# A change to a kernel

A Trainium2 kernel in raw Bass. Each change is traced through the code before it is run; then its result is given, and at the end why.

## The inputs

From the reference program:

~~~python
kernel_name = 'mk_conv_attn_hybrid_d4_conv_nhwc768_r4_7e69f8'
~~~

The reference program's inputs, by name, type and shape:

~~~text
x: float32 [8, 16, 16, 192]
L0_conv_qkv_w: float32 [192, 576]
L0_conv_qkv_b: float32 [576]
L0_conv_proj_w: float32 [192, 192]
L0_conv_proj_b: float32 [192]
L0_conv_rel_pos_h: float32 [27, 16]
L0_conv_rel_pos_w: float32 [27, 16]
L0_conv_norm1_w: float32 [192]
L0_conv_norm1_b: float32 [192]
L0_conv_norm2_w: float32 [192]
L0_conv_norm2_b: float32 [192]
L0_conv_fc1_w: float32 [192, 768]
L0_conv_fc1_b: float32 [768]
L0_conv_fc2_w: float32 [768, 192]
L0_conv_fc2_b: float32 [192]
L1_conv_w_qkv: float32 [192, 576]
L1_conv_b_qkv: float32 [576]
L1_conv_w_proj: float32 [192, 192]
L1_conv_b_proj: float32 [192]
L1_conv_rel_pos_h: float32 [63, 16]
L1_conv_rel_pos_w: float32 [63, 16]
L2_attn_W_kqv: float32 [192, 576]
L2_attn_b_kqv: float32 [576]
L2_attn_W_proj: float32 [192, 192]
L2_attn_b_proj: float32 [192]
L2_ffn_router_w: float32 [8, 192]
L2_ffn_w1: float32 [8, 512, 192]
L2_ffn_w2: float32 [8, 192, 512]
L3_attn_w_qkv: float32 [192, 576]
L3_attn_w_out: float32 [192, 192]
L3_attn_b_out: float32 [192]
L3_ffn_w_router: float32 [4, 192]
L3_ffn_gamma1: float32 [192]
L3_ffn_beta1: float32 [192]
L3_ffn_w1: float32 [1344, 192]
L3_ffn_b1: float32 [1344]
L3_ffn_w2: float32 [384, 960]
L3_ffn_b2: float32 [384]
~~~

## The kernel

This version passes the check below. Parts that the changes do not touch are left out, as marked.

~~~python
from contextlib import ExitStack
import numpy as np
import concourse.bass as bass
from concourse import mybir
F32 = mybir.dt.float32
BF16 = mybir.dt.bfloat16
ALU = mybir.AluOpType
ACT = mybir.ActivationFunctionType
AX = mybir.AxisListType
B, HH, WW, D = 8, 16, 16, 192
NTOK = HH * WW
HEADS, HD = 12, 16
QUADS, QH = 3, 4
IMGS = 2
TURNS = B // IMGS
T = IMGS * NTOK
TT = T // 128
CH = 96
WS = 14
# ... lines 20 to 23 left out
BLOCK = NPAD // 2
EB = 2 * WS
MLP = 4 * D
NM = MLP // 128
E2, I2 = 8, 512
EARLY = 5
E3 = 4
CAP = NTOK // 2
SEGS = [(0, 24), (24, 48), (48, 96), (96, 192)]
MASKED = -1e30
VW = 2 * HD
WL = 2 * QUADS * 128 + D
class Attn:
    def __init__(self, name, scale, rel=0, pad=False, causal=False):
        self.name, self.scale, self.rel, self.pad, self.causal = name, scale, rel, pad, causal
        kinds = ("pads", "full") if pad else ("full",)
        self.units = [(kind, 2 * s + k) for s in range(QUADS) for kind in kinds for k in range(2)]
        self.per = 2 * len(kinds)
        self.lag = 5 if pad else 3
L0 = Attn("l0", HD ** -0.5, rel=WS, pad=True)
L1 = Attn("l1", HD ** -0.5, rel=HH)
L2 = Attn("l2", HD ** -0.5, causal=True)
L3 = Attn("l3", D ** -0.5)
L4 = Attn("l4", HD ** -0.5)
# ... lines 48 to 58 stand in the diff
WITH_B2_HIDDEN = "SchShTShcWhScTScSVTScSVScV"
WITH_B2_NEXT = "ScnSnTSncWnScTScSVTScSVScV"
class Signals:
    def __init__(self, nc, ctx, loop, names, per):
        self.sem = {n: ctx.enter_context(nc.semaphore(f"{loop}_{n}")) for n in names}
        self.per = {n: per.get(n, 1) for n in names}
        self.made = dict.fromkeys(names, 0)
class Port:
    def __init__(self, signals):
        self.s = signals
        self.seen = dict.fromkeys(signals.sem, 0)
        self.base = dict(self.seen)
        self.stage(0, 0)
        self.starting = True
    def stage(self, turn, coming=None, rounds=0, looping=False):
        self.turn, self.coming, self.rounds, self.looping = turn, coming, rounds, looping
        self.starting = False
        self.seen["dve_step"] = 0
    def next(self, name, n=1):
        self.seen[name] += n
        return self.s.sem[name], self.rounds * self.s.per[name] + self.seen[name]
    def passed(self, name, n):
        self.seen[name] += n
    def mark(self):
        self.base = dict(self.seen)
    def behind(self, name, n):
        return self.base[name] + n > self.seen[name]
# ... lines 86 to 96 left out
NAMES = ["dve_step", "var_ready", "rstd_ready", "gvar_ready", "grstd_ready", "rows_ready", "turned", "xt_ready",
         "xt0_ready", "xt1_ready", "q01_mm", "q2k0_mm", "k12_mm", "v_mm", "q01_ready", "q2k0_ready", "k12_ready",
         "v_ready", "rel_mm", "rel_ready", "strips_ready", "packed", "n_var", "n_rstd", "n_rows", "n_turned", "n_xt0",
         "n_xt1", "sc_mm", "max_done", "neg_mm", "shift_done", "st_mm", "exp_done", "pv_mm", "at_ready", "back_mm",
         "div_done", "proj_mm", "fc1_mm", "h_ready", "fc2_mm", "stat_ready", "stat_mm", "gate_mm", "gate_in",
         "gate_exp", "turn_end", "waited"]
NAMES_B = ["dve_step", "pool_step", "var_ready", "rstd_ready", "rows_ready", "y_normed", "y_ready", "xg_ready", "turned", "xt_ready",
           "q01_mm", "q2k0_mm", "k12_mm", "v_mm", "q01_ready", "q2k0_ready", "k12_ready", "v_ready",
           "n_var", "n_rstd", "n_rows", "n_turned", "n_xt", "n_q01_mm", "n_q2k0_mm", "n_k12_mm", "n_v_mm", "n_q01_ready",
           "n_q2k0_ready", "n_k12_ready", "n_v_ready", "sc_mm", "max_done", "neg_mm", "shift_done", "st_mm", "exp_done",
           "pv_mm", "at_ready", "back_mm", "div_done", "proj_mm", "ffn2_mm", "fc1_mm", "h_ready", "gate_mm", "gate_in",
           "gate_exp", "choice_in", "choice_mm", "side_free", "turn_end", "waited"]
def play(plan, attend, **sides):
    at = dict.fromkeys("STVW", 0)
    for piece in plan:
# ... lines 112 to 114 left out
        elif sides[piece] is not None:
            next(sides[piece], None)
def start_a(q, run, jobs):
# ... lines 118 to 120 left out
    run(q, L0, 0, START_A, n=first(q, 1))
def round_a(q, run, jobs, more):
    first, a1, a2, a3 = jobs
    run(q, L0, 1, WITH_A1_L0, c=a1(q, 0))
    run(q, L1, 0, WITH_A1_L1, c=a1(q, 1))
    run(q, L1, 1, WITH_A2, c=a2(q, 0))
    run(q, L2, 0, WITH_A2, c=a2(q, 1))
    run(q, L2, 1, WITH_A3_L2, c=a3(q, 0), n=first(q, 0) if more else None)
    if more:
        run(q, L0, 0, WITH_A3_L0, c=a3(q, 1), n=first(q, 1))
# ... lines 131 to 135 left out
    for im in range(IMGS):
# ... lines 137 to 152 left out
def by_window(z, packed):
# ... lines 154 to 156 left out
    for hs, ws, at in parts:
        n = (hs.stop - hs.start) * (ws.stop - ws.start)
        if len(z.shape) == 2:
            out.append((z.rearrange("p (h w) -> p h w", h=HH)[:, hs, ws],
                        packed[:, at:at + n].rearrange("p (h w) -> p h w", h=hs.stop - hs.start)))
        else:
            out.append((z.rearrange("p s (h w) -> p s h w", h=HH)[:, :, hs, ws],
                        packed[:, :, at:at + n].rearrange("p s (h w) -> p s h w", h=hs.stop - hs.start)))
    return out
def program(nc, a, out, per):
    with ExitStack() as ctx:
# ... lines 168 to 176 left out
        xt = sb("xt", CH + 1, 2, T)
# ... lines 178 to 210 left out
        ties = sb("ties", 128, 2, NTOK)
# ... lines 212 to 223 left out
        hid2 = zone[:, 0:8 * T].rearrange("p (m t) -> p m t", m=8)
# ... lines 225 to 241 left out
        rw = sb("rw", 128, 2 * E2 * I2)
        n0, n1 = 2 * WS * 128, 2 * HH * 128
        relw = {"l0": rw[:, 0:n0].rearrange("p (a h n) -> p a h n", a=2, h=WS),
                "l1": rw[:, n0:n0 + n1].rearrange("p (a h n) -> p a h n", a=2, h=HH)}
        es = {"l0": rw[:, n0 + n1:n0 + n1 + NTOK], "l1": rw[:, n0 + n1 + NTOK:n0 + n1 + 2 * NTOK]}
        epad = sb("epad", 128, NPAD)
        moe1 = rw[0:CH, :].rearrange("p (c e i) -> p c e i", c=2, e=E2)
# ... lines 249 to 251 left out
        ffn1 = rw[0:CH + 1, 0:n2].rearrange("p (c n) -> p c n", c=2)
        ffn2 = rw[:, n2:n3].rearrange("p (m f n) -> p m f n", m=NM, f=2)
        ffn2a = rw[0:CH + 1, n3:n3 + 4 * D].rearrange("p (c f n) -> p c f n", c=2, f=2)
        cols = sb("cols", CH + 1, 2, 4)
        gb3 = sb("gb3", 128, 2, D)
        ident = sb("ident", 128, 128)
# ... lines 258 to 263 left out
        ps = ctx.enter_context(nc.psum_tensor("ps", [128, 8, 512], F32))
        ld_x, ld_x_rest, ld_qkv, ld_rel, ld_rest, ld_b, ld_moe, ld_late, ld_ffn = (
            sem(n) for n in ("ld_x", "ld_x_rest", "ld_qkv", "ld_rel", "ld_rest", "ld_b", "ld_moe", "ld_late",
                          "ld_ffn"))
# ... lines 268 to 271 left out
        sm = Signals(nc, ctx, "m", ["dve_step", "var_ready", "rstd_ready", "rows_ready", "turned", "xt0_ready",
# ... lines 273 to 275 left out
        loads_qkv = [(ident[:, :], a["ident"]), (cols[:, :, :], a["cols"]), (one16[:, :], a["one16"]), (wts["l0"], a["lw0"])]
        loads_rel = [(rw[:, 0:n0], a["relw0"]), (winrow[:, :], a["winrow"]), (es["l0"], a["es0"]), (epad[:, :], a["epad"]),
                     (kpad, a["kpad"]), (vpad[:, :, :], a["vpad"]), (tri[:, :], a["tri"])]
        loads_rest = [(fc1[:, :, :], a["fc1"]), (fc2[:, :, :], a["fc2"]), (fc2b[:, :], a["fc2b"]),
                      (ggrp[:, :], a["ggrp"]), (wts["l1"], a["lw1"]), (rw[:, n0:n0 + n1], a["relw1"]),
                      (es["l1"], a["es1"]), (wts["l2"], a["lw2"]), (rout[:, :, :], a["rout"]),
                      (wp[:, :, :, :], a["wp"])]
        loads_b = [(lw2[:, :, :, :], a["lwb"]), (gb3[:, :, :], a["gb3"]), (ties[:, :, :], a["ties"])]
# ... lines 284 to 293 left out
            for dst, src in loads_qkv:
                sp.dma_start(dst, src).then_inc(ld_qkv, 16)
            for dst, src in loads_rel:
                sp.dma_start(dst, src).then_inc(ld_rel, 16)
            for dst, src in loads_rest:
                sp.dma_start(dst, src).then_inc(ld_rest, 16)
            sp.dma_start(xall[:, TT:, :], tokens[:, TT:, :]).then_inc(ld_x_rest, 16)
            for dst, src in loads_b:
                sp.dma_start(dst, src).then_inc(ld_b, 16)
            sp.wait_ge(sa.sem["proj_mm"], (TURNS - 1) * 3 * IMGS + 2 * IMGS)
            sp.dma_start(moe1, a["moe1"]).then_inc(ld_moe, 16)
            sp.dma_start(moe2[:, 0:EARLY], a["moe2"][:, 0:EARLY]).then_inc(ld_moe, 16)
            sp.wait_ge(sa.sem["proj_mm"], TURNS * 3 * IMGS)
            sp.dma_start(moe2[:, EARLY:], a["moe2"][:, EARLY:]).then_inc(ld_late, 16)
            sp.wait_ge(sm.sem["turn_end"], TURNS)
            for dst, src in loads_ffn:
                sp.dma_start(dst, src).then_inc(ld_ffn, 16)
            with sp.Fori(0, TURNS) as t:
                sp.wait_ge(sbb.sem["turn_end"], (t + 1) * IMGS)
                sp.dma_start(out.rearrange("(t p) d -> p t d", p=128)[:, bass.ds(t * TT, TT), :],
                             turn_x(t)).then_inc(stored, 16)
            sp.wait_ge(stored, 16 * TURNS)
        @block.tensor
# ... lines 317 to 325 stand in the diff
                    for j in range(2):
                        r0 = 32 * (2 * (i % 2) + j)
                        r, rr = slice(r0, r0 + 32), slice(r0, r0 + 32)
                        if kind == "pads":
                            o = ps[:, j, 0:NPAD]
                            if at == 0:
                                last = mm(o, qb[r, im, s, 128:NTOK], kpad[r, s, :], True, False)
                            else:
                                last = mm(o, relt[rr, im, s, 128:NTOK], epad[rr, :], False, True)
                            continue
                        half = at // 2 if l.rel else at
                        hs = slice(half * 128, half * 128 + 128)
                        o = ps[:, j, half * NTOK:(half + 1) * NTOK]
                        if l.causal:
                            last = pe.matmul(ps[:, j, half * 128:half * 256 + 128], qb[r, im, s, hs],
                                             kb[r, im, s, 0:128 + 128 * half], start=False, stop=True,
                                             skip_group_check=True)
                        elif l.rel and at % 2:
                            last = mm(o, relt[rr, im, s, hs], es[l.name][rr, :], False, True)
                        else:
                            last = mm(o, qb[r, im, s, hs], kb[r, im, s, :], True, not l.rel)
                    return last
                def second_scores(unit, at):
                    kind, i = unit
                    s = i // 2
                    for j in range(2):
# ... lines 352 to 354 left out
                        if kind == "pads":
                            ks = slice(half * BLOCK, (half + 1) * BLOCK)
                            o = ps[0:BLOCK, 2 + j, half * EDGE:(half + 1) * EDGE]
                            if at % 2 == 0:
                                last = mm(o, kpad[r, s, ks], qm[r, s, INNER:], True, False)
                            else:
                                last = mm(o, epad[rr, ks], relt[rr, im, s, INNER:], False, True)
# ... lines 362 to 367 left out
                        elif l.rel and at % 2:
                            last = mm(o, es[l.name][rr, hs], relt[rr, im, s, :], False, True)
                        else:
                            last = mm(o, kb[r, im, s, hs], qm[r, s, :], True, not l.rel)
                    return last
                def masks(front, back):
                    wide = [128, 2, 128]
                    for j in range(2):
                        if front is not None:
                            pe.matmul(ps[:, j, :].rearrange("p (f k) -> p f k", f=2)[:, :, 0:128], ident16[:, :],
                                      tri16[:, :].unsqueeze(1).to_broadcast(wide), start=True, stop=False,
                                      skip_group_check=True)
                        if back is not None:
                            pe.matmul(ps[:, 2 + j, :].rearrange("p (f k) -> p f k", f=2)[:, :, 0:128], tri16[:, :],
                                      ident16[:, :].unsqueeze(1).to_broadcast(wide), start=True, stop=False,
                                      skip_group_check=True)
                def scores(k):
# ... lines 385 to 387 left out
                    if front and k and q.behind("max_done", k):
                        pe.wait_ge(*q.to("max_done", k))
                    if back:
                        if q.behind("shift_done", b // l.per + 1):
                            pe.wait_ge(*q.to("shift_done", b // l.per + 1))
                        if b and q.behind("exp_done", b):
                            pe.wait_ge(*q.to("exp_done", b))
# ... lines 395 to 403 left out
                        if at < parts2:
                            last = second_scores(back, at)
                            if at == parts2 - 1:
                                last.then_inc(*q.adds("st_mm"))
                def shift(s):
                    if q.behind("max_done", l.per * (s + 1)):
                        pe.wait_ge(*q.to("max_done", l.per * (s + 1)))
                    for half in range(2):
                        last = pe.transpose(ps[:, 5, half * 128:half * 128 + 128], neg[:, s % 2, half, :], ident[:, :])
                    last.then_inc(*q.adds("neg_mm"))
                def values(s):
                    if q.behind("exp_done", l.per * (s + 1)):
                        pe.wait_ge(*q.to("exp_done", l.per * (s + 1)))
                    bank, t0 = (4, s * NTOK) if s < 2 else (5, NTOK)
                    for k in range(2):
                        c0 = 128 * k if l.causal else 0
                        for j in range(QH):
                            last = mm(ps[32 * j:32 * j + 32, bank, t0 + c0:t0 + NTOK], vb[:, im, k, s * QH + j, :],
                                      pk[:, (2 * s + j // 2) % 4, j % 2, k, 0:NTOK - c0], k == 0, k == 1)
                        if l.pad and k == 0:
                            for block in range(2):
                                for j in range(QH):
                                    mm(ps[32 * j:32 * j + 32, bank, t0 + INNER:t0 + NTOK], vpad[:, s * QH + j, :],
# ... lines 427 to 437 stand in the diff
                            if l.rel:
                                pe.wait_ge(*q.next("strips_ready"))
                            if l.pad:
                                pe.wait_ge(*q.next("packed"))
                                pe.wait_ge(const_ready, 1)
                            q.mark()
                        scores(k)
                    elif kind == "T":
                        shift(k)
                    elif kind == "W":
# ... lines 448 to 453 stand in the diff
                return piece
            def run(q, l, im, plan, **sides):
                play(plan, paired(q, l, im), **sides)
            def flip(q, z, im):
                for c in range(2):
                    for i in range(2):
                        last = pe.transpose(ps[0:CH + 1, 6 + c, i * 128:(i + 1) * 128],
                                            z[:, 2 * im + i, c * CH:c * CH + CH + 1], ident[:, :])
                last.then_inc(*q.adds("turned"))
            def quad_b(l, xi, s, bank, at):
                for c in range(2):
                    last = mm(ps[:, bank, at:at + NTOK], wts[l.name][:, c, s * 128:(s + 1) * 128], xi[:, c, :],
                              c == 0, c == 1)
                return last
            def value_rows(l, xi, bank):
                for i in range(2):
                    for c in range(2):
                        last = mm(ps[:, bank, i * D:(i + 1) * D], xi[:, c, i * 128:(i + 1) * 128],
                                  wts[l.name][:, c, 768:768 + D], c == 0, c == 1)
                return last
            def qkv_a(q, l, im):
                xi = xt[:, :, im * NTOK:(im + 1) * NTOK]
                xk = xp if l.pad else xi
                quad_b(l, xi, 0, 6, 0)
                quad_b(l, xi, 1, 6, NTOK).then_inc(*q.adds("q01_mm"))
                yield
                quad_b(l, xi, 2, 7, 0)
                quad_b(l, xk, 3, 7, NTOK).then_inc(*q.adds("q2k0_mm"))
                yield
                pe.wait_ge(*q.next("q01_ready"))
                quad_b(l, xk, 4, 6, 0)
                quad_b(l, xk, 5, 6, NTOK).then_inc(*q.adds("k12_mm"))
                yield
                pe.wait_ge(*q.next("q2k0_ready"))
                value_rows(l, xk, 7).then_inc(*q.adds("v_mm"))
                yield
                if l.rel:
                    rwt = relw[l.name]
                    if l.pad:
                        pe.wait_ge(ld_rel, 16 * len(loads_rel))
# ... lines 494 to 499 stand in the diff
                            last = pe.matmul(o[:, :, k, :], rwt[:, 0, at % l.rel, :], qi[:, :, at, :],
                                             start=k == 0, stop=True, skip_group_check=True)
                        last.then_inc(*q.adds("rel_mm"))
# ... lines 503 to 508 stand in the diff
                            last = pe.matmul(o[:, :, :, k], rwt[:, 1, at % l.rel, :], qi[:, :, :, at],
                                             start=k == 0, stop=True, skip_group_check=True)
                        last.then_inc(*q.adds("rel_mm"))
                        yield
            def first_a(q, im):
                yield
                yield
                pe.wait_ge(*q.next("n_rows"))
                rows_in = 2 * (1 - im)
                for c in range(2):
                    for i in range(2):
                        last = pe.transpose(ps[0:CH + 1, 6 + c, i * 128:(i + 1) * 128],
                                            xn[:, rows_in + i, c * CH:c * CH + CH + 1], ident[:, :])
                last.then_inc(*q.adds("n_turned"))
                yield
                pe.wait_ge(*q.next("n_xt0"))
                pe.wait_ge(*q.next("n_xt1"))
                yield from qkv_a(q, L0, im)
            def project(q, l, im):
                for i in range(2):
                    t0 = im * NTOK + i * 128
                    for c in range(2):
                        last = mm(ps[:, 6, i * D:(i + 1) * D], xt[:, c, t0:t0 + 128], wp[:, LAYERS.index(l), c, :],
# ... lines 532 to 537 stand in the diff
                for i in range(2):
                    t0 = im * NTOK + i * 128
                    for c in range(2):
                        last = mm(ps[:, 6, i * n:(i + 1) * n], xt[0:CH, c, t0:t0 + 128], w[:, c, :], c == 0, c == 1)
                last.then_inc(*q.adds("gate_mm"))
                yield
# ... lines 544 to 550 stand in the diff
                pe.wait_ge(*q.next("xt0_ready"))
                pe.wait_ge(*q.next("xt1_ready"))
                for k, bank in enumerate((6, 7, 6)):
                    if k == 2:
                        pe.wait_ge(*q.next("h_ready"))
                    for m in (2 * k, 2 * k + 1):
                        for c in range(2):
                            last = mm(ps[:, bank, m % 2 * NTOK:(m % 2 + 1) * NTOK], fc1[:, c, m * 128:(m + 1) * 128],
                                      xi[:, c, :], c == 0, c == 1)
                    last.then_inc(*q.adds("fc1_mm"))
                    yield
                pe.wait_ge(*q.next("h_ready"))
                for i in range(2):
                    o = ps[:, 7, i * D:(i + 1) * D]
                    mm(o, ones[0:1, :], fc2b[:, :], True, False)
                    for m in range(NM):
                        if i == 0 and m == 4:
                            pe.wait_ge(*q.next("h_ready"))
                        last = mm(o, hid[:, m, i * 128:(i + 1) * 128], fc2[:, m, :], False, m == NM - 1)
                    if i:
                        last.then_inc(*q.adds("fc2_mm"))
                    yield
                pe.wait_ge(*q.next("rows_ready"))
                flip(q, x, im)
                yield
                pe.wait_ge(*q.next("stat_ready"))
                mm(ps[0:CH, 6, NTOK:NTOK + 2], ggrp[:, :], gst[:, 0, :]).then_inc(*q.adds("stat_mm"))
                yield
                pe.wait_ge(*q.next("stat_ready"))
# ... lines 580 to 592 stand in the diff
                yield from qkv_a(q, L2, im)
# ... lines 594 to 600 stand in the diff
                pe.wait_ge(*q.next("gate_in"))
                yield
            def first_b(q, im):
                t_bank, q01_bank, q2k0_bank, k12_bank, v_bank = (0, 1, 2, 3, 2) if im else (2, 3, 2, 0, 1)
                yield
                yield
                pe.wait_ge(*q.next("n_rows"))
                for c in range(2):
                    for i in range(2):
                        at = c * NTOK + i * 128
                        last = pe.transpose(ps[0:CH + 1, t_bank, at:at + 128], xn[:, 2 * im + i, c * CH:c * CH + CH + 1],
                                            ident[:, :])
                last.then_inc(*q.adds("n_turned"))
                yield
                pe.wait_ge(*q.next("n_xt"))
                quad_b(L3, xp, 0, q01_bank, 0)
                quad_b(L3, xp, 1, q01_bank, NTOK).then_inc(*q.adds("n_q01_mm"))
                yield
                if im:
                    pe.wait_ge(*q.next("n_q01_ready"))
                    yield
                quad_b(L3, xp, 2, q2k0_bank, 0)
                quad_b(L3, xp, 3, q2k0_bank, NTOK).then_inc(*q.adds("n_q2k0_mm"))
                yield
# ... lines 625 to 638 left out
            def hidden_b(q, im):
                xi = xt[:, :, im * NTOK:(im + 1) * NTOK]
                for k, bank in enumerate((2, 3, 2)):
                    if k == 2:
                        pe.wait_ge(*q.next("h_ready"))
                    for m in (2 * k, 2 * k + 1):
                        for c in range(2):
                            last = mm(ps[:, bank, m % 2 * NTOK:(m % 2 + 1) * NTOK], ffn1[:, c, m * 128:(m + 1) * 128],
# ... lines 647 to 651 left out
            def back(q, im, free):
# ... lines 653 to 655 left out
                elif free:
                    pe.wait_ge(*q.next(free))
                pe.wait_ge(*q.next("at_ready"))
                for i in range(2):
                    for s in range(QUADS):
                        last = pe.transpose(ps[:, 6 + i, s * 128:(s + 1) * 128], ou[:, s, i * 128:(i + 1) * 128],
                                            ident[:, :])
# ... lines 663 to 668 left out
            def chain_b1(q, im):
                yield from back(q, im, "after qkv" if im else "side_free")
                yield from project(q, L3, im)
                pe.wait_ge(*q.next("rows_ready"))
                flip(q, lx, im)
                yield
                yield from gate_logits(q, rout[:, :, E2:E2 + E3], im)
                pe.wait_ge(*q.next("choice_in"))
                pe.sem_inc(*q.adds("waited"))
                for e in range(E3):
                    for half in range(2):
                        at = (e % 2) * NTOK + half * 128
                        last = pe.transpose(ps[:, 6 + e // 2, at:at + 128],
                                            p4[:, half, e:e + 1].to_broadcast([128, 128]), ident[:, :])
# ... lines 683 to 686 left out
                pe.sem_inc(*q.adds("waited"))
                for half in range(2):
                    for e in range(E3):
                        for k in range(3):
                            last = mm(ps[:, 6, half * E3 + e:half * E3 + e + 1], ahead[:, e, 2 * k + half, :],
# ... lines 692 to 710 left out
            def chain_b2(q, im):
                yield from back(q, im, "side_free" if im else "after qkv")
                h = hids[im]
                for i in range(2):
                    o = ps[:, 6, i * D:(i + 1) * D]
                    rows_i = slice(i * 128, (i + 1) * 128)
                    for m in range(4):
                        mm(o, h[:, m, rows_i], ffn2[:, m, 0, :], m == 0, False)
                    yield
                    for m in range(4, NM):
                        mm(o, h[:, m, rows_i], ffn2[:, m, 0, :], False, False)
                    for c in range(2):
                        t0 = im * NTOK + i * 128
                        last = mm(o, xt[:, c, t0:t0 + 128], ffn2a[:, c, 0, :], False, c == 1)
# ... lines 725 to 739 left out
            mm(ps[:, 0, 0:E2], ones[:, :], imp[:, :]).then_inc(imp_mm, 1)
            def over(q):
                pe.wait_ge(*q.next("rows_ready"))
                for c in range(2):
                    n = CH + c
                    for i in range(TT):
                        last = pe.transpose(ps[0:n, c, i * 128:(i + 1) * 128], xn[:, i, c * CH:c * CH + n],
                                            ident[:, :])
                    last.then_inc(*q.adds("turned"))
            def up(q, e):
                for m in range(4):
                    if e:
                        pe.wait_ge(*q.next("h_ready"))
                    for c in range(2):
                        last = mm(ps[:, m, :], moe1[:, c, e, m * 128:(m + 1) * 128], xt[0:CH, c, :],
                                  c == 0, c == 1)
                    last.then_inc(*q.adds("fc1_mm"))
            def down(q, e, more):
# ... lines 758 to 765 left out
                for i in range(TT):
                    o = ps[:, 4 + 2 * (e % 2) + i // 2, (i % 2) * D:(i % 2 + 1) * D]
                    for m in range(4):
                        last = mm(o, hid2[:, 4 * (e % 2) + m, i * 128:(i + 1) * 128], moe2[:, e, m, :],
# ... lines 770 to 802 left out
        def _(act):
            def paired(q, l):
                n = len(l.units)
                def exponents(b):
                    kind, i = l.units[b]
                    if q.behind("st_mm", b + 1):
                        act.wait_ge(*q.to("st_mm", b + 1))
                    if i >= 4:
                        if q.behind("pv_mm", (i - 4) // 2 + 1):
# ... lines 812 to 815 left out
                    elif l.causal:
# ... lines 817 to 821 left out
                    act.activation(dst, src, ACT.Exp).then_inc(*q.adds("exp_done"))
                def piece(kind, k):
# ... lines 824 to 828 left out
                    elif kind == "V" and k == QUADS - 1:
                        act.wait_ge(*q.to("pv_mm", QUADS))
                        quads01 = ps[:, 4, :].rearrange("p (s t) -> p s t", s=2)
                        quad2 = ps[:, 5, NTOK:T].rearrange("p (s t) -> p s t", s=1)
# ... lines 833 to 870 left out
                            act.wait_ge(*q.next("rel_mm"))
                            act.activation(relt[:, im, :, half * 128:(half + 1) * 128],
                                           ps[:, 6 + half, 0:QUADS * 128].rearrange("p (s t) -> p s t", s=QUADS),
                                           ACT.Copy).then_inc(*q.adds("rel_ready"))
                        yield
                    q.passed("rel_mm", 4 if l.pad else 2)
                    yield
                    yield
            def keep_xt0(q, im, w):
                return act.activation(xt[0:CH, 0, im * NTOK:(im + 1) * NTOK], ps[0:CH, 6, 0:NTOK], ACT.Identity,
                                      scale=cols[0:CH, 0, w:w + 1], bias=cols[0:CH, 0, w + 1:w + 2])
            def first_a(q, im):
                yield
                yield
                act.wait_ge(*q.next("n_turned"))
                keep_xt0(q, im, 0)
                for z, packed in by_window(ps[0:CH, 6, 0:NTOK], xp[0:CH, 0, :]):
                    ins = act.activation(packed, z, ACT.Identity, scale=cols[0:CH, 0, 0:1], bias=cols[0:CH, 0, 1:2])
                ins.then_inc(*q.adds("n_xt0"))
                yield
                yield from qkv_a(q, L0, im)
            def chain_a1(q, im):
                yield
# ... lines 894 to 899 stand in the diff
                for k, bank in enumerate((6, 7, 6)):
                    act.wait_ge(*q.next("fc1_mm"))
                    act.activation(hid[:, 2 * k:2 * k + 2, :].rearrange("p m t -> p (m t)"), ps[:, bank, :],
                                   ACT.Gelu).then_inc(*q.adds("h_ready"))
                    yield
                yield
                yield
# ... lines 907 to 912 stand in the diff
                yield
                yield from qkv_a(q, L1, im)
            def chain_a2(q, im):
                yield
# ... lines 917 to 928 stand in the diff
                yield
                yield from gate_exp(q, im)
                yield
            def first_b(q, im):
                t_bank, q01_bank, q2k0_bank, k12_bank, v_bank = (0, 1, 2, 3, 2) if im else (2, 3, 2, 0, 1)
                yield
                yield
                act.wait_ge(*q.next("n_turned"))
                act.activation(xp[:, :, :], ps[0:CH + 1, t_bank, :].rearrange("p (c t) -> p c t", c=2), ACT.Copy)\
                    .then_inc(*q.adds("n_xt"))
                yield
                act.wait_ge(*q.next("n_q01_mm"))
                act.activation(q3[:, im, 0:2, :].rearrange("p s t -> p (s t)"), ps[:, q01_bank, :], ACT.Copy)\
                    .then_inc(*q.adds("n_q01_ready"))
                yield
                if im:
                    yield
                act.wait_ge(*q.next("n_q2k0_mm"))
                act.activation(q3[:, im, 2, :], ps[:, q2k0_bank, 0:NTOK], ACT.Copy)
                keys(L3, k3[:, im, 0, :], ps[:, q2k0_bank, NTOK:T]).then_inc(*q.adds("n_q2k0_ready"))
                yield
                if not im:
                    yield
# ... lines 952 to 966 left out
            def chain_b1(q, im):
# ... lines 968 to 973 left out
                yield from gate_exp(q, im)
# ... lines 975 to 1033 left out
        def _(pool):
# ... lines 1035 to 1043 left out
            def chain_b1(q, im):
# ... lines 1045 to 1047 left out
                g3 = gb3[:, :, :].unsqueeze(2).to_broadcast([128, 2, 2, D])
# ... lines 1049 to 1058 left out
                pool.sem_inc(*q.adds("waited"))
# ... lines 1060 to 1104 left out
        def _(dve):
# ... lines 1106 to 1131 left out
            def divide(q):
# ... lines 1133 to 1136 left out
                dve.tensor_tensor(att[:, :, 0:D].rearrange("p i (h d) -> p i h d", h=HEADS), z[:, :, :, 0:HD],
                                  rsum[:, :, :].unsqueeze(3).to_broadcast([128, 2, HEADS, HD]),
                                  ALU.mult).then_inc(*q.adds("div_done"))
            def position_sums(q, l, im):
                if l.pad and q.starting and im == 0:
                    dve.wait_ge(ld_rel, 16 * len(loads_rel))
                    dve.tensor_copy(tri16[:, :], tri[:, :])
                    dve.tensor_copy(ident16[:, :], ident[:, :])
                    dve.tensor_scalar(kpad, kpad, L0.scale, one16[:, 0:1], ALU.mult, ALU.add).then_inc(const_ready, 1)
                def put(z, at, n, w):
                    dst = relt[:, im, :, at:at + n * w].rearrange("p s (h w) -> p s h w", h=n)
                    row = winrow[:, at:at + n * w].rearrange("p (h w) -> p h w", h=n)
                    return dve.tensor_tensor(dst, z, row.unsqueeze(1).to_broadcast([128, QUADS, n, w]), ALU.add)
# ... lines 1150 to 1183 left out
            def qkv_a(q, l, im):
# ... lines 1185 to 1191 left out
                if l.rel:
                    yield from position_sums(q, l, im)
            def paired(q, l, im):
                qb = bufs[l.name][0]
                n = len(l.units)
                def row_max(u):
                    if q.behind("sc_mm", u + 1):
# ... lines 1199 to 1218 left out
                def shift(s):
                    if q.behind("neg_mm", s + 1):
# ... lines 1221 to 1223 left out
                def piece(kind, k):
# ... lines 1225 to 1229 left out
                    elif kind == "T":
# ... lines 1231 to 1246 left out
            def probabilities(q, n, im):
# ... lines 1248 to 1252 left out
                dve.tensor_tensor(gl[:, i2, 0:n], lg, gm[:, i2].unsqueeze(2).to_broadcast([128, 2, n]),
# ... lines 1254 to 1259 left out
                return gs[:, i2].unsqueeze(2).to_broadcast([128, 2, n])
# ... lines 1261 to 1272 left out
            def query_key(l, query, key, bank):
                dve.tensor_copy(query, bank[:, 0:NTOK])
                return dve.tensor_scalar(key, bank[:, NTOK:T], l.scale, one16[:, 0:1], ALU.mult, ALU.add)
            def normalise(q, part, im, src, dst, to=None):
                dve.wait_ge(*q.next(("rstd_ready", "n_rstd")[part]))
                to = im if to is None else to
                for i in range(2):
                    k = 2 * im + i
                    ins = dve.tensor_scalar(dst[:, 2 * to + i, 0:D], src[:, k, 0:D], mvs[:, part, k, 0:1],
                                            rstds2[:, part, k:k + 1], ALU.subtract, ALU.mult)
                return ins
            def first_a(q, im):
                dve.sem_inc(*q.adds("waited"))
                moments(q, 1, im, turn_x(q.coming), 1e-5)
                yield
                dve.sem_inc(*q.adds("waited"))
                normalise(q, 1, im, turn_x(q.coming), xn, 1 - im).then_inc(*q.adds("n_rows"))
                yield
                dve.wait_ge(*q.next("n_turned"))
                keep_xt1(im, 0)
                for z, packed in by_window(ps[0:CH + 1, 7, 0:NTOK], xp[:, 1, :]):
                    ins = dve.tensor_scalar(packed, z, cols[:, 1, 0:1], cols[:, 1, 1:2], ALU.mult, ALU.add)
                ins.then_inc(*q.adds("n_xt1"))
                yield
                yield from qkv_a(q, L0, im)
            def chain_a1(q, im):
                divide(q)
# ... lines 1300 to 1307 stand in the diff
                keep_xt1(im, 2).then_inc(*q.adds("xt1_ready"))
                yield
                for _ in range(4):
                    yield
                residual(q, "fc2_mm", 7, im).then_inc(*q.adds("rows_ready"))
                yield
                dve.wait_ge(*q.next("turned"))
                for c in range(2):
                    ins = dve.bn_stats(stats[0:CH, c, :], ps[0:CH, 6 + c, 0:NTOK])
                ins.then_inc(*q.adds("dve_step"))
                dve.wait_ge(*q.own("dve_step"))
                for c in range(2):
                    ins = dve.bn_aggr(mv[0:CH, c, :], stats[0:CH, c, :])
                ins.then_inc(*q.adds("dve_step"))
                dve.wait_ge(*q.own("dve_step"))
                dve.tensor_copy(gst[:, 0, :], mv[0:CH, 0:2, 0]).then_inc(*q.adds("stat_ready"))
                yield
                gmean, gvar = ps[0:CH, 6, NTOK:NTOK + 2], ps[0:CH, 6, NTOK + 2:NTOK + 4]
                dve.wait_ge(*q.next("stat_mm"))
                dve.tensor_tensor(gbi[0:CH, :], gst[:, 0, :], gmean, ALU.subtract).then_inc(*q.adds("dve_step"))
                dve.wait_ge(*q.own("dve_step"))
                dve.tensor_tensor(gbi[0:CH, :], gbi[0:CH, :], gbi[0:CH, :], ALU.mult).then_inc(*q.adds("dve_step"))
                dve.wait_ge(*q.own("dve_step"))
                dve.tensor_tensor(gst[:, 1, :], gbi[0:CH, :], mv[0:CH, 0:2, 1], ALU.add).then_inc(*q.adds("stat_ready"))
# ... lines 1332 to 1337 stand in the diff
                dve.scalar_tensor_tensor(out=gbi[0:CH, :], in0=gmean, scalar=-1.0, in1=gsc[0:CH, :],
                                         op0=ALU.mult, op1=ALU.mult).then_inc(*q.adds("stat_ready"))
                dve.wait_ge(*q.next("stat_ready", 3))
                dve.tensor_scalar(xt[:, 1, im * NTOK:(im + 1) * NTOK], ps[0:CH + 1, 7, 0:NTOK],
                                  gsc[:, 1:2], gbi[:, 1:2], ALU.mult, ALU.add).then_inc(*q.adds("xt1_ready"))
# ... lines 1343 to 1359 stand in the diff
                yield from qkv_a(q, L2, im)
            def chain_a3(q, im):
# ... lines 1362 to 1368 stand in the diff
                r = probabilities(q, E2, im)
                dve.tensor_tensor(pall[:, bass.ds(q.turn * TT + 2 * im, 2), :], ge[:, 2 * im:2 * im + 2, :], r,
                                  ALU.mult).then_inc(*q.adds("turn_end"))
                yield
                yield
            def first_b(q, im):
                dve.sem_inc(*q.adds("waited"))
                moments(q, 1, im, turn_x(q.coming), 1e-5)
                yield
                dve.sem_inc(*q.adds("waited"))
                normalise(q, 1, im, turn_x(q.coming), xn).then_inc(*q.adds("n_rows"))
                yield
                yield
                yield
                if im:
                    yield
                yield
                if not im:
                    yield
                yield
                yield
                yield
            def hidden_b(q, im):
                for _ in range(4):
                    yield
            def chain_b1(q, im):
# ... lines 1395 to 1400 left out
                normalise(q, 0, im, x, lx).then_inc(*q.adds("rows_ready"))
                dve.wait_ge(*q.next("rows_ready"))
# ... lines 1403 to 1409 left out
                dve.tensor_tensor(gl[:, i2, 0:E3], lg, gm[:, i2].unsqueeze(2).to_broadcast([128, 2, E3]),
# ... lines 1411 to 1417 left out
                r = gs[:, i2].unsqueeze(2).to_broadcast([128, 2, E3])
# ... lines 1419 to 1421 left out
                for e in range(E3):
# ... lines 1423 to 1425 left out
                    dve.scalar_tensor_tensor(out=ahead[:, e, 0:2, :], in0=row, scalar=p4[:, 0, e:e + 1],
                                             in1=ties[:, 0, :], op0=ALU.is_le, op1=ALU.mult)
                    dve.scalar_tensor_tensor(out=ahead[:, e, 2, :], in0=row[:, 0:128], scalar=p4[:, 0, e:e + 1],
                                             in1=ties[:, 1, 128:NTOK], op0=ALU.is_lt, op1=ALU.mult)
                    dve.scalar_tensor_tensor(out=ahead[:, e, 3, :], in0=row[:, 128:NTOK],
                                             scalar=p4[:, 1, e:e + 1], in1=ties[:, 0, 0:128],
                                             op0=ALU.is_le, op1=ALU.mult)
                    ins = dve.scalar_tensor_tensor(out=ahead[:, e, 4:6, :], in0=row, scalar=p4[:, 1, e:e + 1],
                                                   in1=ties[:, 1, :], op0=ALU.is_lt, op1=ALU.mult)
# ... lines 1435 to 1450 left out
                for e, (c0, c1) in enumerate(SEGS):
                    ins = dve.tensor_tensor(xg[:, i2, c0:c1], yb[:, i2, c0:c1],
                                            sel[:, :, e:e + 1].to_broadcast([128, 2, c1 - c0]), ALU.mult)
# ... lines 1454 to 1460 left out
            def chain_b2(q, im):
# ... lines 1462 to 1471 left out
                for e, (c0, c1) in enumerate(SEGS):
                    ins = dve.tensor_tensor(yb[:, i2, c0:c1],
                                            ps[:, 6, 0:2 * D].rearrange("p (i d) -> p i d", i=2)[:, :, c0:c1],
                                            gate[:, im, :, e:e + 1].to_broadcast([128, 2, c1 - c0]), ALU.mult)
# ... lines 1476 to 1522 left out
            ob = order[:, :].unsqueeze(1).to_broadcast([128, TT, E2])
# ... lines 1524 to 1526 left out
            def gates(q):
# ... lines 1528 to 1531 left out
                for k in range(2):
                    dve.tensor_reduce(gm[:, :], cw[:, :, :], AX.X, ALU.max).then_inc(*q.adds("dve_step"))
                    dve.wait_ge(*q.own("dve_step"))
                    gmb = gm[:, :].unsqueeze(2).to_broadcast([128, TT, E2])
# ... lines 1536 to 1552 left out
                dve.tensor_tensor(cw[:, :, :], cw[:, :, :],
                                   rrun[:, :].unsqueeze(1).to_broadcast([128, TT, E2]), ALU.mult)\
# ... lines 1555 to 1560 left out
                dve.tensor_tensor(cw[:, :, :], cw[:, :, :],
                                   gs[:, :].unsqueeze(2).to_broadcast([128, TT, E2]), ALU.mult)\
                                       .then_inc(*q.adds("dve_step"))
                dve.wait_ge(*q.own("dve_step"))
            def experts(q, more):
# ... lines 1566 to 1568 left out
                for e in range(E2):
# ... lines 1570 to 1577 left out
                    if more and e == 3:
                        norm(q, range(TT), turn_x(q.coming), xn, 1e-5, "rows_ready")
                    if more and e == 6:
                        over(q)
                dve.sem_inc(*q.adds("waited"))
# ... lines 1583 to 1585 left out
            norm(q, range(TT), turn_x(0), xn, 1e-5, "rows_ready")
# ... lines 1587 to 1637 left out
def rel_weights(rh, rw, n):
    o = np.zeros((QH, 32, 2, n, QH, 2, RR), np.float32)
    idx = np.arange(n)[:, None] - np.arange(n)[None, :] + n - 1
    for j in range(QH):
        for axis, table in enumerate((rh, rw)):
# ... lines 1643 to 1646 left out
def constants():
# ... lines 1648 to 1669 left out
    ties = np.stack([np.hstack([i[:, None] < i[None, :], all_ones]),
                     np.hstack([all_ones, i[:, None] > i[None, :]])], 1).astype(np.float32)
    return {"es0": strips(e0), "es1": strips(e1), "epad": strips(epad), "winrow": strips(winrow),
            "one16": one16, "ties": ties, "tri": np.where(i[None, :] > i[:, None], MASKED, 0).astype(np.float32),
            "ident": np.eye(128, dtype=np.float32),
            "ggrp": np.where(c[:, None] == c[None, :], 1 / 6, 0).astype(np.float32)}
def kernel(**inputs):
    import concourse.bacc as bacc
    from concourse.bass_utils import run_bass_kernel_spmd as run
# ... lines 1679 to 1690 left out
    w1t = i["L3_ffn_w1"].T
# ... lines 1692 to 1701 left out
    for n, name in enumerate(("norm1_w", "norm1_b", "norm2_w", "norm2_b")):
        cols[0:CH, :, n] = i["L0_conv_" + name].reshape(2, CH).T
# ... lines 1704 to 1710 left out
    a["rout"] = np.concatenate([by_chunk(i["L2_ffn_router_w"].T), by_chunk(i["L3_ffn_w_router"].T)], 2)
# ... lines 1712 to 1714 left out
    w2t = i["L3_ffn_w2"].T.reshape(MLP + D, 2, D)
# ... lines 1716 to 1727 left out
~~~

## The check

Each version is built for the chip and then run in the instruction-level simulator with its race detector on. The run must end, and the outputs must be finite and agree with the reference within bounds. A version can fail by a data race, a semaphore race, a deadlock, NaN or inf, wrong values, a read of memory that it has not written, or a refusal by the build. The simulator fills memory that was never written with NaN and refuses most reads of bytes that still belong to an earlier tile.

## Change 1, to the kernel above

~~~diff
--- before.py
+++ after.py
@@ -48,11 +48,11 @@
 LAYERS = L0, L1, L2, L3
 PAIRS = 6
 START_A = "SnSnSnSnTSnSnSnSnTSnSnVSnSTSSVSSSV"
-WITH_A1_L0 = "ScScScScTScccScScScTScScVScScTScScVScScScVc"
-WITH_A1_L1 = "ScScTScScTScccScVcTScSVcScVcccccccc"
-WITH_A2 = "ScScTScSTScSVTcScSVcScV"
-WITH_A3_L2 = "ScnSncTScSTScSVTcScnSVnSnVnnnnnn"
-WITH_A3_L0 = "ScnSncScScTScScnSSnTSnSnVSnSnTSnSnVSnSSV"
+WITH_A1_L0 = "ScScScSWTcScScScScTScScVcScScTWScVSWWcScScScccVccc"
+WITH_A1_L1 = "ScScWTScSWTcScWScccVcTcScScVcScWVcWWcccccccc"
+WITH_A2 = "ScScWTScSWWTcSWcWSVTcScScVcScV"
+WITH_A3_L2 = "ScSncWTScSWWTcSWcWSVTcnSccSnVnSnVnnnnnn"
+WITH_A3_L0 = "ScnScnScSWTcScScSccSnTSnSnVSnSnTSnSnVSnSnSV"
 PLAIN = "SSTSSTSSVTSSVSV"
 WITH_B1_NEXT = "nSncSncTSncnWWnScWTScSVTcSncSVScnVcnWcc"
 WITH_B1_HIDDEN = "nScnhSchTSchWWhScWTScSVTcSncWSVScnVcnWcc"
@@ -317,9 +317,12 @@
         def _(pe):
             def mm(o, w, m, start=True, stop=True):
                 return pe.matmul(o, w, m, start=start, stop=stop)
+            def fill(o):
+                mm(o.rearrange("p (f k) -> p f k", f=2), ident[:, :], ident[:, :].unsqueeze(1).to_broadcast([128, 2, 128]))
             def paired(q, l, im):
                 qb, kb, vb = bufs[l.name]
                 n = len(l.units)
+                valued = []
                 def first_scores(unit, at):
                     kind, i = unit
                     s = i // 2
@@ -427,11 +430,12 @@
                                        pkp[:, (2 * s + j // 2) % 4, j % 2, block, :], False, False)
                     last.then_inc(*q.adds("pv_mm"))
                 def warm():
-                    if q.behind("exp_done", n):
-                        o = ps[:, 4, NTOK:T]
+                    if len(valued) < 2:
+                        fill(ps[:, 4, NTOK:T])
+                    elif len(valued) == 2:
+                        fill(ps[:, 5, NTOK:T])
                     else:
-                        o = ps[:, 2, 0:NTOK]
-                    mm(o, ident[:, :], ties[:, 0, :])
+                        fill(ps[:, 2, 0:NTOK])
                 def piece(kind, k):
                     if kind == "S":
                         if k == 0:
@@ -448,6 +452,7 @@
                         warm()
                     else:
                         values(k)
+                        valued.append(k)
                         if k == QUADS - 1:
                             q.ended(("max_done", "exp_done"), n)
                             q.ended(("shift_done",), QUADS)
@@ -494,6 +499,7 @@
                     qi = (qn if l.pad else qt[:, im]).rearrange("p s (h w) -> p s h w", h=HH)
                     for half in range(2):
                         pe.wait_ge(*q.next("v_ready" if half else "k12_ready"))
+                        fill(ps[:, 6 + half, 0:NTOK])
                         o = ps[:, 6 + half, 0:QUADS * 128].rearrange("p (s h w) -> p s h w", s=QUADS, h=8)
                         for k in range(8):
                             at = 8 * half + k
@@ -503,6 +509,7 @@
                         yield
                     for half in range(2):
                         pe.wait_ge(*q.next("rel_ready"))
+                        fill(ps[:, 6 + half, 0:NTOK])
                         o = ps[:, 6 + half, 0:QUADS * 128].rearrange("p (s h w) -> p s h w", s=QUADS, h=HH)
                         for k in range(8):
                             at = 8 * half + k
@@ -532,6 +539,10 @@
                                   c == 0, c == 1)
                 last.then_inc(*q.adds("proj_mm"))
                 yield
+            def normed(q):
+                yield
+                yield
+                pe.wait_ge(*q.next("rows_ready"))
             def gate_logits(q, w, im):
                 n = w.shape[2]
                 pe.wait_ge(*q.next("xt_ready"))
@@ -544,7 +555,7 @@
             def chain_a1(q, im):
                 yield from back(q, im, None)
                 yield from project(q, L0, im)
-                pe.wait_ge(*q.next("rows_ready"))
+                yield from normed(q)
                 flip(q, xn, im)
                 yield
                 xi = xt[:, :, im * NTOK:(im + 1) * NTOK]
@@ -580,13 +591,14 @@
                 mm(ps[0:CH, 6, NTOK + 2:NTOK + 4], ggrp[:, :], gst[:, 1, :]).then_inc(*q.adds("stat_mm"))
                 q.passed("stat_ready", 1)
                 yield
+                yield
                 pe.wait_ge(*q.next("xt0_ready"))
                 pe.wait_ge(*q.next("xt1_ready"))
                 yield from qkv_a(q, L1, im)
             def chain_a2(q, im):
                 yield from back(q, im, "after qkv" if im else None)
                 yield from project(q, L1, im)
-                pe.wait_ge(*q.next("rows_ready"))
+                yield from normed(q)
                 flip(q, xn, im)
                 yield
                 pe.wait_ge(*q.next("xt_ready"))
@@ -594,7 +606,7 @@
             def chain_a3(q, im):
                 yield from back(q, im, None if im else "after qkv")
                 yield from project(q, L2, im)
-                pe.wait_ge(*q.next("rows_ready"))
+                yield from normed(q)
                 flip(q, xn, im)
                 yield
                 yield from gate_logits(q, rout[:, :, 0:E2], im)
@@ -894,6 +906,8 @@
                 keep_xt(q, im)
                 yield
                 yield
+                yield
+                yield
                 act.wait_ge(*q.next("turned"))
                 keep_xt0(q, im, 2).then_inc(*q.adds("xt0_ready"))
                 yield
@@ -907,6 +921,7 @@
                 q.passed("turned", 1)
                 yield
                 yield
+                yield
                 act.wait_ge(*q.next("stat_ready", 3))
                 act.activation(xt[0:CH, 0, im * NTOK:(im + 1) * NTOK], ps[0:CH, 6, 0:NTOK], ACT.Identity,
                                scale=gsc[0:CH, 0:1], bias=gbi[0:CH, 0:1]).then_inc(*q.adds("xt0_ready"))
@@ -917,12 +932,16 @@
                 keep_xt(q, im)
                 yield
                 yield
+                yield
+                yield
                 keep_xt(q, im)
                 yield
                 yield from qkv_a(q, L2, im)
             def chain_a3(q, im):
                 yield
                 keep_xt(q, im)
+                yield
+                yield
                 yield
                 yield
                 keep_xt(q, im)
@@ -1300,8 +1319,10 @@
                 yield
                 q.passed("turned", 1)
                 yield
+                yield
                 first_residual(q, im)
                 moments(q, 0, im, x, 1e-5)
+                yield
                 normalise(q, 0, im, x, xn).then_inc(*q.adds("rows_ready"))
                 yield
                 dve.wait_ge(*q.next("turned"))
@@ -1332,6 +1353,7 @@
                 yield
                 dve.wait_ge(*q.next("stat_mm"))
                 dve.tensor_scalar(ve[0:CH, 0:2], gvar, 1e-5, None, ALU.add).then_inc(*q.adds("gvar_ready"))
+                yield
                 dve.wait_ge(*q.next("grstd_ready"))
                 dve.tensor_copy(gsc[0:CH, :], rstd[0:CH, 0:2]).then_inc(*q.adds("dve_step"))
                 dve.wait_ge(*q.own("dve_step"))
@@ -1343,17 +1365,19 @@
                 yield
                 yield from qkv_a(q, L1, im)
             def later_norm(q, im, keep):
+                yield
                 residual(q, "proj_mm", 6, im).then_inc(*q.adds("dve_step"))
                 dve.wait_ge(*q.own("dve_step"))
                 if keep:
                     dve.tensor_copy(image_x(q.turn, im), x[:, 2 * im:2 * im + 2, 0:D])
                 moments(q, 0, im, x, 1e-5)
+                yield
                 normalise(q, 0, im, x, xn).then_inc(*q.adds("rows_ready"))
             def chain_a2(q, im):
                 divide(q)
                 yield
                 yield
-                later_norm(q, im, False)
+                yield from later_norm(q, im, False)
                 yield
                 yield
                 q.passed("turned", 2)
@@ -1362,7 +1386,7 @@
                 divide(q)
                 yield
                 yield
-                later_norm(q, im, True)
+                yield from later_norm(q, im, True)
                 yield
                 yield
                 q.passed("turned", 2)
~~~

### Trace

1. Hunks in order.
 - Plans: five phase A strings gain `W` and extra `c`, with some T/V/S moved.
 - `fill(o)` is a plain matmul of `ident` by a broadcast `ident` into 256 columns. `valued` is a new list per `paired` call.
 - `warm`: target is bank 4 columns 256:512, bank 5 columns 256:512, or bank 2 columns 0:256. The moving operand was `ties` and is now `ident`.
 - The V piece appends to `valued`.
 - `qkv_a` on PE: two fills into banks 6 and 7 before the position products.
 - `normed` adds two yields before `rows_ready` in a1, a2 and a3. PE a1 also gains one before the L1 projections.
 - ACT: two yields before the `turned` step in a1, a2 and a3, and one before `stat_ready` in a1.
 - DVE: one yield before the residual, one between `moments` and `normalise`, one before `grstd_ready`. `later_norm` becomes a generator and both callers use `yield from`.

2. Is `fill` legal? The output `ps[:, b, 256 columns]` rearranges to [128, 2, 128]. The stationary operand is [128,128] F32 and the moving one is [128,2,128] with a zero step, a read-side broadcast of the kind `masks` uses. The output is 256 fp32, within one 2 KiB bank. `ident` arrives with `loads_qkv`, and PE transposes use it in the first `n` pieces, before any `W`. START_A has no `W`, and its position fills come after transposes with `ident`.

3. Do the plans still consume every unit? L0 has 12 units and lag 5, so it needs 17 S.
 - WITH_A1_L0: T0 follows S3, T1 follows S7, V0 follows S9, T2 follows S11, V1 follows S12, V2 follows S16.
 - WITH_A3_L0: T0 after S3, T1 after S7, V0 after S9, T2 after S11, V1 after S13, V2 after S16.
 - WITH_A2 and WITH_A3_L2 have 9 S (6 units, lag 3), 3 T and 3 V.
 - WITH_A1_L1 keeps the order of its predecessor: T0 after S1, T1 after S3, T2 after V0.

4. Are the dependencies behind V met? In L0, V0 waits `exp_done` 4. Unit b=3 is scored at S8, before V0. V1 waits 8, and b=7 is scored at S12, just before V1 in A1_L0. V2 waits 12, and b=11 is scored at S16. ACT holds `i >= 4` until `pv_mm` 1, first at b=8 (S13), and V0 is earlier. In L1 and L2, b=4 is at S7 and V0 comes after S5. No cycle appears.

5. Do the chains finish? PE a1 yields: back 2, project 1, normed 2, flip 1, fc1 3, fc2 2, flip 1, statistics 2, extra 1, `qkv_a` 8, so 23. WITH_A1_L0 has 3+1+4+2+1+2+1+3+2+1+3 = 23 `c`. PE a2 is 2+1+2+1+4 = 10, and WITH_A2 has 10. PE a3 is 2+1+2+1+1+1 = 8, and both A3 plans have 8. `first_a` is 3+8 = 11, and both have 11 `n`. The two lines of `back` that yield are left out; the count of two agrees with these totals.

6. Do the engines stay aligned? a2: PE projects at c3 and flips at c6. DVE does divide c1, residual and moments c4, normalise c5, idle c6, `qkv_a` at c7. ACT does `keep_xt` at c2 and c6, then `qkv_a` at c7. a1 matches: DVE normalises at c5, all meet at c6, the fc2 residual is at c11, statistics run at c13 and c14, PE idles at c15 while DVE and ACT write xt, and all begin `qkv_a` at c16. Bank 6 with the projection is not overwritten between c3 and c6, because `pe.wait_ge(*q.next("rows_ready"))` precedes the flip.

7. Can the split between `moments` and `normalise` mix data? `moments(q, 0, ...)` and `moments(q, 1, ...)` feed `mvs[:, part]` and `rstds2[:, part]`, separate slots. In the A3 plans n1 precedes c4, as it preceded c3 before, so the order of `n_var` and `var_ready` is the same. In A3_L2, n2 follows c6. In A3_L0, n2 falls between c2 and c3, so `n_rstd` does not depend on `var_ready` of that run. The producer of rstd is in left-out lines.

8. Does `xn` clash? a3(0) writes rows 0,1 and first(0) writes rows 2,3 (`1 - im`). a3(1) writes rows 2,3 at c5, after the earlier `n_turned` was awaited by DVE. Closed.

9. Do banks 6 and 7 clash between c and n? In both A3 plans n3, the first PSUM writer of `first_a`, comes after c8, and c8 holds `pe.wait_ge(*q.next("gate_in"))`.

10. Bank 4 fill: could ACT still be reading the previous run's values? ACT reads `ps[:, 4, :]` after `pv_mm` and raises `at_ready`. PE waits `at_ready` inside `back`. First W in each plan follows 3, 2, 2, 2 and 3 `c` pieces (A3_L2 reads `ScSncW`). DVE's `divide` is in its first piece, so the `back_mm` step, and with it that wait, belongs to the first `c`. PE issues in order, so the fill follows the wait.

11. Does the fill harm V0's result in the same bank? The W after T2 in A1_L0 has one value group done. Per the Trainium skill's PSUM page, `first_mm` clears bits, not data, over the bank; group 0 is closed, and V1 begins with `k == 0` start. Columns 0:256 keep their data.

12. Bank 5 fill is the sharpest place: DVE reads bank 5 columns 0:256 for shift 2, and the same page raises PSUM_COLLISION for two engines in one bank and quadrant. In A1_L0 the sequence is T2 W S12 V1 S13 W W. W after T2 has `len(valued) == 1`, so it goes to bank 4. S13 has b = 8, and `shift_done` 8//4+1 = 3 is awaited before the two fills. DVE has left bank 5 by then. For L1, S7 (b=4) awaits `shift_done` 3 before V1. A2 and both A3 plans have no W between V1 and V2.

13. Do moved T pieces overwrite bank 5 early? T1 follows S7 (b=2, `shift_done` 1) and T2 follows S11 (b=6, `shift_done` 2). In short layers T1 follows S3 (b=0) and T2 follows S5 (b=2). Each is ordered.

14. Bank 2 fill needs `len(valued) == 3`. `values(2)` awaited `exp_done` for all n units, so ACT has finished with bank 2. In the B plans W still picks bank 4 before V1 and bank 2 after V2, the old footprint.

15. Position fills: each comes after `k12_ready`/`v_ready` or `rel_ready`, the wait that guards the product into 0:384 of the same bank. The first product has `start=k == 0`, which clears the bits the fill set, and k = 1.. overwrite their own columns. All 384 columns are rewritten before `rel_mm`. No stale sum.

16. Weighing: no fault found. The riskiest new access is the bank 5 fill in A1_L0, closed by `pe.wait_ge(*q.to("shift_done", b // l.per + 1))` at S13. Residual doubt lies in left-out lines of `back`, `moments` and the pool side. The forecast is a pass.

Verdict before the run: it passes the check (chance of passing: 87 in 100).

### Result

The version passed the check. It also gave the right result on a Trainium2 chip.

## Why change 1 passed

A near version failed with a data race:

~~~text
RaceCondition: Single-core race (core 0)
READ(rw) without proper synchronization with prior op WRITE(rw) that updates ld_moe to 16, but this READ only waited on ld_moe >= 0. The prior op is SDMA packets on HWDGE queue of SP (qSPDynamicHW) engines 0,1,2,3,4,5,6,7,8,9,10,11,12,13,14,15 (#26 on engine 0).
Prior Instruction I-79 :  SP DMACopy wait:S[a_proj_mm]>=22 out=[dt.float32@rw_set:[[8192, 96], [1, 8192]]] in=[dt.float32@in_moe1_set:[[8192, 96], [1, 8192]]] queue=qSPDynamicHW mode=Copy oob_is_err=True cce_op=AluOpType.bypass single_packet=False ant_dge_precooked=True  update:S[ld_moe]+=16
[cut]
~~~

From that version to this one:

~~~diff
--- before.py
+++ after.py
@@ -318,6 +318,6 @@
             def mm(o, w, m, start=True, stop=True):
                 return pe.matmul(o, w, m, start=start, stop=stop)
-            def fill(o, z):
-                mm(o, ident[:, :], z)
+            def fill(o):
+                mm(o.rearrange("p (f k) -> p f k", f=2), ident[:, :], ident[:, :].unsqueeze(1).to_broadcast([128, 2, 128]))
             def paired(q, l, im):
                 qb, kb, vb = bufs[l.name]
@@ -431,11 +431,10 @@
                     last.then_inc(*q.adds("pv_mm"))
                 def warm():
-                    z = rw[:, 0:NTOK] if l in (L0, L1, L2) else ties[:, 0, :]
                     if len(valued) < 2:
-                        fill(ps[:, 4, NTOK:T], z)
+                        fill(ps[:, 4, NTOK:T])
                     elif len(valued) == 2:
-                        fill(ps[:, 5, NTOK:T], z)
+                        fill(ps[:, 5, NTOK:T])
                     else:
-                        fill(ps[:, 2, 0:NTOK], z)
+                        fill(ps[:, 2, 0:NTOK])
                 def piece(kind, k):
                     if kind == "S":
@@ -501,5 +500,5 @@
                     for half in range(2):
                         pe.wait_ge(*q.next("v_ready" if half else "k12_ready"))
-                        fill(ps[:, 6 + half, 0:NTOK], rw[:, 0:NTOK])
+                        fill(ps[:, 6 + half, 0:NTOK])
                         o = ps[:, 6 + half, 0:QUADS * 128].rearrange("p (s h w) -> p s h w", s=QUADS, h=8)
                         for k in range(8):
@@ -511,5 +510,5 @@
                     for half in range(2):
                         pe.wait_ge(*q.next("rel_ready"))
-                        fill(ps[:, 6 + half, 0:NTOK], rw[:, 0:NTOK])
+                        fill(ps[:, 6 + half, 0:NTOK])
                         o = ps[:, 6 + half, 0:QUADS * 128].rearrange("p (s h w) -> p s h w", s=QUADS, h=HH)
                         for k in range(8):
~~~

Each new fill needs a PSUM target nobody is using and an operand that stays put. The operand is the easiest to get wrong, because `moe1 = rw[0:CH, :]...` overlays the position weights. SP loads it after `(TURNS - 1) * 3 * IMGS + 2 * IMGS` = 3·6 + 4 = 22 projections, while L2 work is still to come.

The near version's `warm` read `rw[:, 0:NTOK]` for L0, L1 and L2. In the last turn, `a2(q, 1)` makes projection 22 at c3 of `WITH_A2`, and that plan still has `WW` after it; `WITH_A3_L2` has more. The message names the SP DMACopy with `wait:S[a_proj_mm]>=22` and a read that waited only on `ld_moe >= 0`. The reader is cut from the message; likely it is an L2 warm fill.

Here every fill reads `ident`, loaded with `loads_qkv` and not overlaid by any printed line. The deciding rule, that a read of bytes a prior DMA writes must be ordered with its completion, is in the message and on the skill's DMA page.

On the PSUM side, the riskiest target is bank 5. `pe.wait_ge(*q.to("shift_done", b // l.per + 1))` at S13 (b = 8, value 3) precedes the fills after V1 in `WITH_A1_L0`.

The trace in hindsight. The forecast was right. Step 2 settled who loads `ident` before the first fill; step 12 closed the bank 5 target. Step 2 did not ask whether a later load reuses the operand's bytes, which is what broke the near version.

The recount gives 23, 10 and 8 `c` pieces for a1, a2 and a3, 11 `n` pieces, and `shift_done` 3 at S13. 

Step 5 took the two yields of `back` from left-out lines. Step 10 placed `back_mm`, and with it the `at_ready` wait, in the first `c` by inference from `divide`, whose wait is left out. Step 7 left the rstd producer open. The pass, in the simulator and on the chip, shows no fault from these doubts in the runs made.

To carry over. When filler matmuls are added, check the bytes they read as well as the bank they write: look for every later load into a buffer that overlays the operand, and for the semaphore value that releases that load.
